# A change to a kernel

A Trainium2 kernel in raw Bass. Each change is traced through the code before it is run; then its result is given, and at the end why.

## The inputs

From the reference program:

~~~python
kernel_name = 'mk_adaln_attn_ffn_d1_seqx_r8_e46ab3'
~~~

The reference program's inputs, by name, type and shape:

~~~text
x: float32 [32, 32, 512]
itok_B_0_15: int32 [32]
L0_cond_weights: float32 [16, 32, 32]
L0_attn_wq: float32 [512, 4096]
L0_attn_wk: float32 [512, 1024]
L0_attn_wv: float32 [512, 1024]
L0_attn_wo: float32 [4096, 512]
L0_cond2_weights: float32 [16, 32, 32]
L0_ffn_qweight: float32 [512, 512]
L0_ffn_weight_scale: float32 []
L0_ffn_bias: float32 [512]
~~~

## The kernel

This version passes the check below. Parts that the changes do not touch are left out, as marked.

~~~python
from contextlib import ExitStack
import numpy as np
import concourse.bass as bass
from concourse import mybir
F32 = mybir.dt.float32
F32R = mybir.dt.float32r
BF16 = mybir.dt.bfloat16
I32 = mybir.dt.int32
ALU = mybir.AluOpType
ACT = mybir.ActivationFunctionType
AX_X = mybir.AxisListType.X
P = 128
BATCH, T, HID = 32, 32, 512
HEADS, KV, HD = 32, 8, 128
CONDS = 16
REP = HEADS // KV
ROWS = BATCH * T
TILES = ROWS // P
BPT = P // T
KC = HID // P
HALF = ROWS // 2
TPU = TILES // 2
BPU = HALF // T
ITEMS = 1 + REP
SCALE = 1.0 / float(np.sqrt(HD))
MASKED = -1.0e30
FP8_MAX = 448.0
EXP_BITS = 0x7F800000
HALF_BIT = 0x00400000
SHIFT = float(2 ** 20)
LEAST = 1.5 * 2.0 ** 14
C_SVAL, C_CSEL, C_BLOCK, C_COS, C_SIN, C_IDENT, C_TRI = 0, 4, 36, 40, 72, 104, 232
C_FIRST = C_COS
C_WIDTH = C_TRI + T
V_LATE = 4
V_SLOTS = 4
BY_POOL = (1, 3)
BIAS_ROWS = 33
SOFT_STEPS = 7
PRODUCTS = 7
SUMS = 7
SUM_PRODUCT = (2, 3, 4, 5, 5, 6, 7)
ITEM_SUM = (3, 5, 6, 7)
# ... lines 44 to 65 left out
def build(nc, x, itok, conds, wq, wk, wv, wo, qweight, w_scale, bias, consts, v_mem, out):
    with ExitStack() as ctx:
        def sb(name, shape, dt=F32, area=ctx):
            return area.enter_context(nc.sbuf_tensor(name, shape, dt))
        def sem(name):
            return ctx.enter_context(nc.semaphore(name))
# ... lines 72 to 80 left out
        with ExitStack() as products:
            hT_hi = sb("hT_hi", [P, KC, ROWS], F32R, products)
            hT_lo = sb("hT_lo", [P, KC, ROWS], F32R, products)
# ... lines 84 to 95 left out
            with ExitStack() as steady:
                q_rot = sb("q_rot", [P, 2, REP, HALF], F32, steady)
                k_rot = sb("k_rot", [P, 2, HALF], F32, steady)
                q_swap = [sb(f"q_swap{i}", [P, HALF], F32, steady) for i in range(2)]
                first_p, second_u, third_u = (sb(n, [P, HALF], F32, steady) for n in ("first_p", "second_u", "third_u"))
# ... lines 101 to 109 left out
                v_st = [sb(f"v_st{i}", [P, TPU, HD], F32, steady) for i in range(2)]
                wq_hi = sb("wq_hi", [P, PRODUCTS, 2, HD], F32R, steady)
                wq_lo = sb("wq_lo", [P, PRODUCTS, 2, HD], F32R, steady)
                wk_hi = sb("wk_hi", [P, KC, HD], F32R, steady)
                wk_lo = sb("wk_lo", [P, KC, HD], F32R, steady)
                wo_hi = sb("wo_hi", [P, REP, HID], F32R, steady)
                wo_lo = sb("wo_lo", [P, REP, HID], F32R, steady)
                raw_q = sb("raw_q", [P, 2, KC, 2 * HD], F32, steady)
                raw_k = sb("raw_k", [P, KC, HD], F32, steady)
                raw_o = sb("raw_o", [P, REP, HID], F32, steady)
        w8 = sb("w8", [P, KC, HID], BF16)
        wT = sb("wT", [P, KC, HID], BF16)
        y8 = sb("y8", [P, TILES, HID], BF16)
        raw_w8 = sb("raw_w8", [P, KC, HID])
        y_kept = sb("y_kept", [P, TPU, HID])
        y_divs = sb("y_divs", [P, TILES, HID])
        o2_hi = sb("o2_hi", [P, TPU, REP * P], F32R)
        o2_lo = sb("o2_lo", [P, TPU, REP * P], F32R)
        wo7_hi = sb("wo7_hi", [P, REP, HID], F32R)
        wo7_lo = sb("wo7_lo", [P, REP, HID], F32R)
        bank = [ctx.enter_context(nc.psum_tensor(f"bank{i}", [P, 512], F32)) for i in range(8)]
        a_ps, b_ps, c_ps, d_ps, e_ps, spare_ps = bank[0:6]
        product_ps = [a_ps, b_ps, c_ps, d_ps, b_ps, c_ps, e_ps]
        item_ps = [d_ps, b_ps, c_ps, e_ps, a_ps]
        k_ps = a_ps
        o_ps = [c_ps, d_ps, spare_ps, e_ps]
        o2_ps = [b_ps, c_ps, d_ps, e_ps]
        s_ps = [spare_ps, a_ps]
        w_ps = bank[6:8]
        h_ps = bank[0:3]
        sel_ps = [bank[3], bank[4], bank[5], bank[7]]
        v_ps = bank[6:8]
        y_ps = [spare_ps, a_ps, spare_ps, a_ps, b_ps, c_ps, d_ps, e_ps]
        wT_ps = [spare_ps, a_ps]
        f_ps = [spare_ps, a_ps, bank[6], bank[7], b_ps, c_ps, d_ps, e_ps]
        dma_const, dma_cond, dma_cond_w, dma_ffn = (sem(n) for n in ("dma_const", "dma_cond", "dma_cond_w", "dma_ffn"))
        dma_x = [sem(f"dma_x{i}") for i in range(TILES // 2)]
        dma_wv = [sem(f"dma_wv{i}") for i in range(2)]
        dma_v = [sem(f"dma_v{i}") for i in range(V_SLOTS)]
        dma_vst = [sem(f"dma_vst{i}") for i in range(2)]
# ... lines 150 to 152 left out
        tok_step, sel_lhs, sel_mm, wbd_done, wbd2_done = (sem(n) for n in ("tok_step", "sel_lhs", "sel_mm", "wbd_done", "wbd2_done"))
        h_mm, h_lo_done, h_kept = sem("h_mm"), sem("h_lo_done"), sem("h_kept")
        t_full_done, t_hi_done, t_lo_done = sem("t_full_done"), sem("t_hi_done"), sem("t_lo_done")
        wv_hi_done, wv_lo_done, v_mm, v_copied = sem("wv_hi_done"), sem("wv_lo_done"), sem("v_mm"), sem("v_copied")
        w_summed, wq_hi_done, wq_lo_done, wk_hi_done, wk_lo_done = (
            sem(n) for n in ("w_summed", "wq_hi_done", "wq_lo_done", "wk_hi_done", "wk_lo_done"))
        wo_hi_done, wo_lo_done = sem("wo_hi_done"), sem("wo_lo_done")
        prod_mm, key_mm, first_kept, sum_done = sem("prod_mm"), sem("key_mm"), sem("first_kept"), sem("sum_done")
        swap_done, rope_cos, rope_mul, rope_done = sem("swap_done"), sem("rope_cos"), sem("rope_mul"), sem("rope_done")
        scores_mm, s_turned, soft_step, exp_done = sem("scores_mm"), sem("s_turned"), sem("soft_step"), sem("exp_done")
        pv_mm, o_hi_done, o_lo_done, wo_mm, acc_done = (sem(n) for n in ("pv_mm", "o_hi_done", "o_lo_done", "wo_mm", "acc_done"))
# ... lines 164 to 193 left out
        right = [(hT_hi[:, 0:2, half_rows[0]], hT_lo[:, 0:2, half_rows[0]]), (t_hi[:, 1], t_lo[:, 1]), (t_hi[:, 2], t_lo[:, 2]),
                 (hT_hi[:, 2:4, half_rows[0]], hT_lo[:, 2:4, half_rows[0]]), (t_hi[:, 0], t_lo[:, 0]), (t_hi[:, 3], t_lo[:, 3]),
                 (hT_hi[:, 2:4, half_rows[1]], hT_lo[:, 2:4, half_rows[1]])]
        item_row = [0, 1, 0, 1]
        item_head = [0, 1, 1, 0]
        bias_row = raw_k[0:BIAS_ROWS].rearrange("p c n -> p (c n)")
        bias_sc = k_rot[0:BIAS_ROWS, 0, :]
        bias_parts = wk_hi[0:BIAS_ROWS].rearrange("p c n -> p (c n)")
        y_div = lambda t: y_divs[:, t, :]
        y_exp = lambda t: wv_raw[1][:, t, :] if t < TPU else raw_o[:, t - TPU, :]
        f_div = y_exp
        f_keep = second_u[:]
        y_t = lambda t: y_kept[:, t, :] if t < TPU else y_ps[t][:]
        y_sum = [flat(p_tr), flat(s_nat[0])]
        tmp_scaled = [second_u[:], third_u[:]]
        tmp_sum = first_p[:]
        def left_part(h, i):
            a11, a12 = raw_q[:, h, 0:2, 0:HD], raw_q[:, h, 2:4, 0:HD]
            a22 = raw_q[:, h, 2:4, HD:2 * HD]
            return (a11, w_sum[:, 1], w_sum[:, 2], a12, w_sum[:, 0], a22, w_sum[:, 3])[i]
        def item_out(h, k):
            return k_rot[:, h, :] if k == 4 else q_rot[:, item_row[k], 2 * h + item_head[k], :]
        def unit_of(g, h):
            return (g - 2, 1) if h == 0 else (g - 1, 0)
        late = range(2 * TILES - V_LATE, 2 * TILES)
        block = ctx.enter_context(nc.Block())
        @block.sync
        def _(sp):
            sp.dma_start(tok_i[:], itok.unsqueeze(0).broadcast_to([P, BATCH])).then_inc(dma_cond, 16)
            sp.dma_start(cst[:, 0:C_FIRST], consts[:, 0:C_FIRST]).then_inc(dma_cond, 16)
            sp.dma_start(wcond[:], cond_v).then_inc(dma_cond_w, 16)
            for t in range(0, TILES, 2):
                sp.dma_start(xacc[:, t:t + 2, :], x_rows[t:t + 2].rearrange("t p h -> p t h")).then_inc(dma_x[t // 2], 16)
                if t == 2:
                    sp.dma_start(wv_raw[0], wv_v[:, :, 0:512]).then_inc(dma_wv[0], 16)
            sp.dma_start(cst[:, C_FIRST:C_WIDTH], consts[:, C_FIRST:C_WIDTH]).then_inc(dma_const, 16)
            sp.dma_start(wsc[:], w_scale.broadcast_to([P, 1])).then_inc(dma_const, 16)
# ... lines 231 to 233 left out
            def store_values(i):
                n, t = divmod(i, TILES)
                sp.wait_ge(v_copied, i + 1)
                sp.dma_start(v_mem[t, :, n * 512:(n + 1) * 512], v_slot[i % V_SLOTS]).then_inc(dma_v[i % V_SLOTS], 16)
            def load_pair(g, h):
                sp.dma_start(raw_q[:, h], wq_v[:, :, bass.ds((2 * g + h) * 2 * HD, 2 * HD)]).then_inc(dma_q[h], 16)
            def load_values(g, r):
                sp.dma_start(v_st[r][:], v_rows[:, r * TPU:(r + 1) * TPU, bass.ds(g * HD, HD)]).then_inc(dma_vst[r], 16)
# ... lines 242 to 249 left out
            def half(g, h, last):
                n = 2 * g + h
                if not (isinstance(g, int) and g == KV - 1):
                    sp.wait_ge(wq_lo_done, PRODUCTS * (n + 1))
                    load_pair(g + 1, h)
                    if h == 0:
                        sp.wait_ge(wk_lo_done, g + 1)
                        sp.dma_start(raw_k[:], wk_v[:, :, bass.ds((g + 1) * HD, HD)]).then_inc(dma_k, 16)
                if h == 0 and not (isinstance(g, int) and g < 2):
                    sp.wait_ge(wo_lo_done, (g - 1) * REP)
                    sp.dma_start(raw_o[:], wo_v[:, bass.ds((g - 1) * REP, REP), :]).then_inc(dma_o, 16)
                if not (isinstance(g, int) and n < 2):
                    if not (isinstance(g, int) and n < 4):
                        sp.wait_ge(pv_mm, BPT * (n - 3))
                    load_values(g - 1, h)
            half(0, 0, None)
            store_values(late[0])
            store_values(late[1])
            half(0, 1, None)
            store_values(late[2])
            store_values(late[3])
            for i in range(V_SLOTS):
                sp.wait_ge(dma_v[i], 16 * (2 * TILES // V_SLOTS))
            half(1, 0, None)
            half(1, 1, (0, 0))
            with sp.Fori(2, KV - 1) as g:
                half(g, 0, unit_of(g, 0))
                half(g, 1, unit_of(g, 1))
            half(KV - 1, 0, unit_of(KV - 1, 0))
            half(KV - 1, 1, unit_of(KV - 1, 1))
            sp.wait_ge(key_mm, 2 * KV)
            sp.dma_start(raw_w8[:], qw_v).then_inc(dma_ffn, 16)
            sp.wait_ge(wk_lo_done, KV)
            sp.dma_start(bias_row, bias.unsqueeze(0).broadcast_to([BIAS_ROWS, HID])).then_inc(dma_ffn, 16)
            sp.wait_ge(wo_lo_done, (KV - 1) * REP)
            sp.dma_start(raw_o[:], wo_v[:, (KV - 1) * REP:KV * REP, :]).then_inc(dma_o, 16)
            for r in range(2):
                sp.wait_ge(pv_mm, BPT * (2 * (KV - 2) + r + 1))
                load_values(KV - 1, r)
            for t in range(TILES):
                if t in BY_POOL:
                    sp.wait_ge(result_pool, BY_POOL.index(t) + 1)
                else:
                    sp.wait_ge(result, t + 1 - sum(p < t for p in BY_POOL))
                sp.dma_start(out_rows[t], xacc[:, t, :]).then_inc(dma_out, 16)
            sp.wait_ge(dma_out, 16 * TILES)
        @block.gpsimd
        def _(pool):
            def sum_weights(g, h):
                n = 2 * g + h
                pool.wait_ge(dma_q[h], 16 * (g + 1))
                if isinstance(g, int) and n == 0:
                    pool.wait_ge(h_mm, TILES)
                else:
                    pool.wait_ge(wq_lo_done, PRODUCTS * n)
                a11, a12 = raw_q[:, h, 0:2, 0:HD], raw_q[:, h, 2:4, 0:HD]
                a21, a22 = raw_q[:, h, 0:2, HD:2 * HD], raw_q[:, h, 2:4, HD:2 * HD]
                pool.tensor_tensor(w_sum[:, 0], a21, a22, ALU.add).then_inc(w_summed, 1)
                pool.tensor_tensor(w_sum[:, 2], a11, a21, ALU.subtract).then_inc(w_summed, 1)
                pool.wait_ge(w_summed, 4 * n + 1)
                pool.tensor_tensor(w_sum[:, 1], w_sum[:, 0], a11, ALU.subtract).then_inc(w_summed, 1)
                pool.wait_ge(w_summed, 4 * n + 3)
                pool.tensor_tensor(w_sum[:, 3], a12, w_sum[:, 1], ALU.subtract).then_inc(w_summed, 1)
            def q_low(g, h, i):
                n = PRODUCTS * (2 * g + h) + i
                pool.wait_ge(wq_hi_done, n + 1)
                pool.tensor_tensor(wq_lo[:, i], left_part(h, i), wq_hi[:, i].bitcast(F32), ALU.subtract).then_inc(wq_lo_done, 1)
            def k_low(g):
                pool.wait_ge(wk_hi_done, g + 1)
                pool.tensor_tensor(wk_lo[:], raw_k[:], wk_hi[:].bitcast(F32), ALU.subtract).then_inc(wk_lo_done, 1)
            def wo_low(g, h, lo):
                pool.wait_ge(wo_hi_done, g * REP + h + 1)
                hi = wo7_hi if lo is wo7_lo else wo_hi
                pool.tensor_tensor(lo[:, h, :], raw_o[:, h, :], hi[:, h, :].bitcast(F32), ALU.subtract).then_inc(wo_lo_done, 1)
            def rope_add(g, h, k):
                n = 5 * (2 * g + h) + k
                pool.wait_ge(rope_mul, n + 1)
                pool.tensor_tensor(item_out(h, k), item_out(h, k), q_swap[(h + k) % 2][:], ALU.add).then_inc(rope_done, 1)
            for c in range(KC):
                pool.wait_ge(wv_hi_done, c + 1)
                pool.tensor_tensor(wo_lo[:, c, :], raw_o[:, c, :], wo_hi[:, c, :].bitcast(F32), ALU.subtract).then_inc(wv_lo_done, 1)
            for c in range(KC):
                pool.wait_ge(wv_hi_done, KC + c + 1)
                pool.tensor_tensor(o_lo[:, c, :], wv_raw[1][:, c, :], o_hi[:, c, :].bitcast(F32), ALU.subtract).then_inc(wv_lo_done, 1)
            k_low(0)
            sum_weights(0, 0)
            for i in range(PRODUCTS):
                q_low(0, 0, i)
            def half(g, h, split_wo=None):
                follow = (g, 1) if h == 0 else (g + 1, 0)
                more = not (isinstance(g, int) and g == KV - 1 and h == 1)
                if more:
                    sum_weights(*follow)
                if split_wo is not None:
                    for head in range(REP):
                        wo_low(split_wo, head, wo_lo)
                if more:
                    for i in range(4):
                        q_low(*follow, i)
                for k in range(5):
                    rope_add(g, h, k)
                if more:
                    for i in range(4, PRODUCTS):
                        q_low(*follow, i)
                    if h == 1:
                        k_low(g + 1)
            half(0, 0)
            half(0, 1)
            half(1, 0)
            half(1, 1, split_wo=0)
            with pool.Fori(2, KV - 1) as g:
                half(g, 0)
                half(g, 1, split_wo=g - 1)
            half(KV - 1, 0)
            half(KV - 1, 1, split_wo=KV - 2)
            for head in range(REP):
                wo_low(KV - 1, head, wo7_lo)
            for i, t in enumerate(BY_POOL):
                pool.wait_ge(f_back, i + 1)
                pool.tensor_tensor(xacc[:, t, :], f_div(t), xacc[:, t, :], ALU.add).then_inc(result_pool, 1)
        @block.scalar
        def _(act):
            def h_high(t):
                act.wait_ge(h_mm, t + 1)
                act.activation(hT_hi[:, :, t * P:(t + 1) * P], h_ps[t % 3][:].rearrange("p (c r) -> p c r", c=KC), ACT.Copy)
            def h_keep(t):
                act.activation(h_full[:, :, t * P:(t + 1) * P], h_ps[t % 3][:].rearrange("p (c r) -> p c r", c=KC),
                               ACT.Copy).then_inc(h_kept, 1)
            def wv_high(c):
                n = c // KC
                act.wait_ge(dma_wv[n], 16)
                act.activation(wv_hi[n][:, c % KC, :], wv_raw[n][:, c % KC, :], ACT.Copy).then_inc(wv_hi_done, 1)
            def t_high(i):
                act.wait_ge(t_full_done, i + 1)
                slot = (0, 2, 1, 3)[i]
                act.activation(t_hi[:, slot], t_full[:, slot], ACT.Copy).then_inc(t_hi_done, 1)
            wv_high(0)
            for t in range(2):
# ... lines 388 to 397 left out
            act.wait_ge(dma_const, 32)
            act.activation(ident_bf[:], ident, ACT.Copy).then_inc(const_done, 1)
            def q_high(g, h, i):
                n = 2 * g + h
                if i in (0, 3, 5):
                    act.wait_ge(dma_q[h], 16 * (g + 1))
                else:
                    act.wait_ge(w_summed, 4 * n + (0, 3, 2, 0, 1, 0, 4)[i])
                if not (isinstance(g, int) and n == 0):
                    act.wait_ge(prod_mm, PRODUCTS * (n - 1) + i + 1)
                act.activation(wq_hi[:, i], left_part(h, i), ACT.Copy).then_inc(wq_hi_done, 1)
            def k_high(g):
                act.wait_ge(dma_k, 16 * (g + 1))
                if not (isinstance(g, int) and g == 0):
                    act.wait_ge(key_mm, 2 * g)
                act.activation(wk_hi[:], raw_k[:], ACT.Copy).then_inc(wk_hi_done, 1)
            def wo_high(g, hi):
                act.wait_ge(dma_o, 16 * (g + 1))
                if isinstance(g, int) and g == 0:
                    act.wait_ge(v_mm, TILES)
                elif hi is wo7_hi:
                    act.wait_ge(scores_mm, 2 * KV)
                else:
                    act.wait_ge(wo_mm, 2 * TPU * g)
                for head in range(REP):
                    act.activation(hi[:, head, :], raw_o[:, head, :], ACT.Copy).then_inc(wo_hi_done, 1)
            def swap(g, h, k):
                n = 5 * (2 * g + h) + k
                if k == 4:
                    act.wait_ge(key_mm, 2 * g + h + 1)
                else:
                    act.wait_ge(sum_done, SUMS * (2 * g + h) + ITEM_SUM[k])
                if not (isinstance(g, int) and n < 2):
                    act.wait_ge(rope_done, n - 1)
                ps, dst = item_ps[k], q_swap[(h + k) % 2]
                act.activation(dst[0:P // 2, :], ps[P // 2:P, :], ACT.Copy)
                act.activation(dst[P // 2:P, :], ps[0:P // 2, :], ACT.Copy).then_inc(swap_done, 1)
            def keep_first(g, h):
                act.wait_ge(prod_mm, PRODUCTS * (2 * g + h) + 1)
                act.activation(first_p[:], a_ps[:], ACT.Copy).then_inc(first_kept, 1)
            def exponent(g, r):
                u = 2 * g + r
                act.wait_ge(soft_step, SOFT_STEPS * u + 3)
                if isinstance(g, int) and u == 0:
                    act.wait_ge(dma_v[2], 16 * (2 * TILES // V_SLOTS))
                act.activation(s_exp[:], s_nat[r][:], ACT.Exp, scale=SCALE).then_inc(exp_done, 1)
            def o_high(g, r, b, ps=o_ps, hi=o_hi):
                u = 2 * g + r
                act.wait_ge(pv_mm, BPT * u + b + 1)
                act.activation(by_batch(hi, b), by_tile(ps[b]), ACT.Copy).then_inc(o_hi_done, 1)
            k_high(0)
            for i in range(PRODUCTS):
                q_high(0, 0, i)
                if i < 4:
                    t_high(i)
            def half(g, h, last=None, soft=None, split_wo=None):
                follow = (g, 1) if h == 0 else (g + 1, 0)
                more = not (isinstance(g, int) and g == KV - 1 and h == 1)
                if last is not None:
                    o_high(*last, 0)
                    o_high(*last, 1)
                keep_first(g, h)
                if last is not None:
                    o_high(*last, 2)
                    o_high(*last, 3)
                if split_wo is not None:
                    wo_high(split_wo, wo_hi)
                if soft is not None:
                    exponent(*soft)
                if more:
                    for i in range(4):
                        q_high(*follow, i)
                swap(g, h, 0)
                swap(g, h, 1)
                if more:
                    q_high(*follow, 4)
                swap(g, h, 2)
                if more:
                    q_high(*follow, 5)
                swap(g, h, 3)
                if more:
                    q_high(*follow, 6)
                swap(g, h, 4)
                if more and h == 1:
                    k_high(g + 1)
            half(0, 0)
            half(0, 1)
            half(1, 0, soft=(0, 0))
            half(1, 1, last=(0, 0), soft=(0, 1), split_wo=0)
            with act.Fori(2, KV - 1) as g:
                half(g, 0, last=(g - 2, 1), soft=(g - 1, 0))
                half(g, 1, last=(g - 1, 0), soft=(g - 1, 1), split_wo=g - 1)
            half(KV - 1, 0, last=(KV - 3, 1), soft=(KV - 2, 0))
            half(KV - 1, 1, last=(KV - 2, 0), soft=(KV - 2, 1), split_wo=KV - 2)
            for b in range(BPT):
                o_high(KV - 2, 1, b, o2_ps, o2_hi)
            wo_high(KV - 1, wo7_hi)
            exponent(KV - 1, 0)
            def scale_w8(c):
                act.wait_ge(dma_ffn, 16)
                if c >= 2:
                    act.wait_ge(w8_step, 3 * (c - 1))
                act.activation(tmp_scaled[c % 2], raw_w8[:, c, :], ACT.Copy, scale=SHIFT).then_inc(w8_scaled, 1)
            scale_w8(0)
            scale_w8(1)
# ... lines 503 to 508 left out
            def y_copy(t):
                act.wait_ge(y_mm, t + 1)
                act.activation(y_t(t), y_ps[t][:], ACT.Copy).then_inc(y_copied, 1)
            act.wait_ge(wo_mm, TPU * (2 * KV - 2))
            for b in range(BPT):
# ... lines 514 to 516 left out
            for n in range(2):
                act.wait_ge(wT_mm, n + 1)
                src = wT_ps[n][:].bitcast(BF16).rearrange("p (a c o) -> p a c o", a=2, c=KC)
                for i in range(2):
                    dst = wT[:, 2 * i:2 * (i + 1), 2 * n * P:2 * (n + 1) * P].rearrange("p c (a o) -> p a c o", a=2)
                    act.activation(dst, src[:, :, 2 * i:2 * (i + 1), :], ACT.Copy).then_inc(wT_done, 1)
            for t in range(TILES):
                if t == 0:
                    act.wait_ge(tail_vec, 4)
                act.activation(y_div(t), y_t(t), ACT.Copy, scale=col[:, 1:2]).then_inc(y_div_done, 1)
                if t == 1:
                    act.wait_ge(tail_vec, 5)
                if t > 0:
                    act.activation(y_exp(t), y_t(t), ACT.Copy, scale=col[:, 2:3]).then_inc(y_exp_done, 1)
                if t == 1:
                    act.wait_ge(bias_done, 1)
                    act.activation(bias_parts, bias_sc, ACT.Copy).then_inc(bias_hi_done, 1)
            act.wait_ge(f_amax, 1)
            act.activation(f_keep, f_ps[0][:], ACT.Copy).then_inc(f_kept, 1)
            act.wait_ge(tail_vec, 9)
            def f_divide(t):
                act.activation(f_div(t), f_keep if t == 0 else f_ps[t][:], ACT.Copy,
                               scale=col[:, 9:10]).then_inc(f_div_done, 1)
            for t in range(TILES):
                f_divide(t)
                b = {BY_POOL[0] + 2: BY_POOL[0], BY_POOL[1] + 1: BY_POOL[1]}.get(t)
                if b is not None:
                    act.wait_ge(f_clip, b + 1)
                    act.activation(f_div(b), f_div(b), ACT.Copy, scale=col[:, 7:8]).then_inc(f_back, 1)
        @block.tensor
        def _(pe):
            def raise_clock(count):
                for _ in range(count):
                    pe.matmul(bank[7][:], warm[:, 0:P], warm[:], start=True, stop=True)
            pe.wait_ge(warm_done, 1)
            raise_clock(11)
            def select(i):
                pe.wait_ge(sel_lhs, i + 1)
                if i == 0:
                    pe.wait_ge(dma_cond_w, 16)
                for part in range(2):
                    for k in range(4):
                        mm = pe.matmul(sel_ps[i][:, part * 64:(part + 1) * 64], selectors[:, i, k, part * BPT:(part + 1) * BPT, :],
                                       wcond[:, k, :], start=(k == 0), stop=(k == 3))
                mm.then_inc(sel_mm, 1)
            def mix(t):
                pe.wait_ge(wbd_done, t // 2 + 1)
                pe.wait_ge(dma_x[t // 2], 16)
                if t >= 3:
                    pe.wait_ge(h_lo_done, t - 2)
                for c in range(KC):
                    mm = pe.matmul(h_ps[t % 3][:, c * P:(c + 1) * P], xacc[:, t, c * P:(c + 1) * P],
                                   wbd1[:, t, :, :], start=True, stop=True)
                mm.then_inc(h_mm, 1)
            def values(i):
                n, t = divmod(i, TILES)
                hi, lo = wv_hi[n], wv_lo[n]
                if n == 1 and t == 0:
                    pe.wait_ge(wv_lo_done, 2 * KC)
                if i == 0:
                    pe.wait_ge(wbd2_done, TILES // 2)
                pe.wait_ge(h_lo_done, t + 1)
                if i >= 2:
                    pe.wait_ge(v_copied, i - 1)
                rows = slice(t * P, (t + 1) * P)
                for c in range(KC):
                    if i == 0:
                        pe.wait_ge(wv_lo_done, c + 1)
                    pe.matmul(v_ps[i % 2][:], hT_hi[:, c, rows], hi[:, c, :], start=(c == 0), stop=False)
                    pe.matmul(v_ps[i % 2][:], hT_hi[:, c, rows], lo[:, c, :], start=False, stop=False)
                    mm = pe.matmul(v_ps[i % 2][:], hT_lo[:, c, rows], hi[:, c, :], start=False, stop=(c == KC - 1))
                mm.then_inc(v_mm, 1)
# ... lines 589 to 603 left out
            mix(7)
            for i in range(TPU, 2 * TILES - V_LATE):
                values(i)
            def three_pass(dst, pairs):
                n = len(pairs)
                for i, ((l_hi, l_lo), (r_hi, r_lo)) in enumerate(pairs):
                    pe.matmul(dst, l_hi, r_hi, start=(i == 0), stop=False)
                    pe.matmul(dst, l_hi, r_lo, start=False, stop=False)
                    mm = pe.matmul(dst, l_lo, r_hi, start=False, stop=(i == n - 1))
                return mm
            def product(g, h, i):
                pe.wait_ge(wq_lo_done, PRODUCTS * (2 * g + h) + i + 1)
                r_hi, r_lo = right[i]
                three_pass(product_ps[i][:], [((wq_hi[:, i, c, :], wq_lo[:, i, c, :]), (r_hi[:, c, :], r_lo[:, c, :]))
                                              for c in range(2)]).then_inc(prod_mm, 1)
            def pair(g, h, last):
                n = 2 * g + h
                if isinstance(g, int) and n == 0:
                    pe.wait_ge(t_lo_done, 4)
                else:
                    pe.wait_ge(rope_cos, 5 * n)
                    if h == 0:
                        pe.wait_ge(s_turned, 2 * g)
                product(g, h, 0)
                product(g, h, 1)
                if last is not None:
                    u = 2 * last[0] + last[1]
                    pe.wait_ge(o_lo_done, BPT * u + 1)
                product(g, h, 2)
                if last is not None:
                    pe.wait_ge(o_lo_done, BPT * u + 2)
                product(g, h, 3)
                pe.wait_ge(sum_done, SUMS * n + 1)
                product(g, h, 4)
                pe.wait_ge(sum_done, SUMS * n + 2)
                product(g, h, 5)
                if last is not None:
                    pe.wait_ge(o_lo_done, BPT * u + 4)
                product(g, h, 6)
            def key(g, h):
                pe.wait_ge(wk_lo_done, g + 1)
                pe.wait_ge(first_kept, 2 * g + h + 1)
                three_pass(k_ps[:], [((wk_hi[:, c, :], wk_lo[:, c, :]), (hT_hi[:, c, half_rows[h]], hT_lo[:, c, half_rows[h]]))
                                     for c in range(KC)]).then_inc(key_mm, 1)
            def scores(g, r):
                if r == 0:
                    pe.wait_ge(rope_done, 5 * (2 * g + 2))
                for j in range(TPU):
                    for b in range(BPT):
                        cols = slice((j * BPT + b) * T, (j * BPT + b + 1) * T)
                        mm = pe.matmul(s_ps[r][T * b:T * (b + 1), j * P:(j + 1) * P], k_rot[:, r, cols], q_rot[:, r, :, cols],
                                       start=True, stop=True)
                mm.then_inc(scores_mm, 1)
            def attend(g, r, ps=o_ps):
                u = 2 * g + r
                pe.wait_ge(dma_vst[r], 16 * (g + 1))
                pe.wait_ge(soft_step, SOFT_STEPS * (u + 1))
                for j in range(TPU):
                    for b in range(BPT):
                        own = slice(T * b, T * (b + 1))
                        mm = pe.matmul(ps[b][:, j * P:(j + 1) * P], v_st[r][own, j, :], p_tr[own, j * REP:(j + 1) * REP, :],
                                       start=True, stop=True)
                        if j == TPU - 1:
                            mm.then_inc(pv_mm, 1)
            def project_out(g, r, j, left=(o_hi, o_lo), weights=(wo_hi, wo_lo)):
                n = TPU * (2 * g + r) + j
                if j == 0:
                    pe.wait_ge(wo_lo_done, REP * (g + 1))
                    pe.wait_ge(o_lo_done, BPT * (2 * g + r + 1))
                if isinstance(g, int) and n < 2:
                    pe.wait_ge(v_copied, 2 * TILES)
                else:
                    pe.wait_ge(acc_done, n - 1)
                three_pass(w_ps[j % 2][:],
                           [((left[0][:, j, h * P:(h + 1) * P], left[1][:, j, h * P:(h + 1) * P]),
                             (weights[0][:, h, :], weights[1][:, h, :])) for h in range(REP)]).then_inc(wo_mm, 1)
            def half(g, h, last=None, fill=()):
                n = 2 * g + h
                if last is not None:
                    pe.wait_ge(rope_cos, 5 * n)
                    if h == 0:
                        pe.wait_ge(s_turned, 2 * g)
                    attend(*last)
                pair(g, h, last)
                key(g, h)
                for i in fill:
                    values(i)
                if last is not None:
                    project_out(*last, 0)
                    project_out(*last, 1)
                    project_out(*last, 2)
                if h == 1:
                    scores(g, 0)
                    scores(g, 1)
                if last is not None and not (isinstance(g, int) and n == 2 * KV - 1):
                    project_out(*last, 3)
            half(0, 0, fill=late[0:2])
            half(0, 1, fill=late[2:4])
            half(1, 0)
            half(1, 1, last=(0, 0))
# ... lines 704 to 708 left out
            def mix2(t):
                pe.wait_ge(acc_done, TPU * 2 * (KV - 1) + t + 1)
                if t in (2, 3):
                    pe.wait_ge(y_copied, t - 1)
                for c in range(KC):
                    mm = pe.matmul(y_ps[t][:, c * P:(c + 1) * P], xacc[:, t, c * P:(c + 1) * P],
                                   wbd2[:, t, :, :], start=True, stop=True)
                mm.then_inc(y_mm, 1)
            def turn_w8():
                pe.wait_ge(w8_step, 3 * KC)
                pe.wait_ge(const_done, 1)
                pe.wait_ge(y_copied, TPU)
                pe.wait_ge(y_amax, TPU)
                for c in range(KC):
                    dst = wT_ps[c // 2][:].bitcast(BF16)
                    for d in range(KC):
                        mm = pe.transpose(dst[:, (c % 2) * 512 + d * P:(c % 2) * 512 + (d + 1) * P],
                                          w8[:, c, d * P:(d + 1) * P], ident_bf[:])
                    if c % 2:
                        mm.then_inc(wT_mm, 1)
            pe.wait_ge(rope_cos, 5 * 2 * KV)
            attend(KV - 2, 1, o2_ps)
            project_out(KV - 2, 0, 3)
# ... lines 732 to 754 left out
            def spread_max(n):
                ps = w_ps[1] if n == 0 else f_ps[0]
                pe.wait_ge(tail_vec, 5 * n + 1)
                if n == 1:
                    pe.wait_ge(f_kept, 1)
                pe.matmul(ps[:, 0:P], col[:, 4 * n:4 * n + 1].broadcast_to([P, P]), ident,
                          start=True, stop=True).then_inc(tail_mm, 1)
            def hold_clock(dst, count):
                for _ in range(count):
                    pe.matmul(dst, w8[:, 0, 0:P], w8[:, 0, :], start=True, stop=True)
# ... lines 765 to 785 left out
        def _(dve):
# ... lines 787 to 798 left out
            def select_pair(i):
                eq_b = tok_eq[:, :, 2 * i * BPT:2 * (i + 1) * BPT].unsqueeze(3).broadcast_to([P, 4, 2 * BPT, T])
                dve.tensor_tensor(selectors[:, i], eq_b, csel_b, ALU.mult).then_inc(sel_lhs, 1)
            def spread_blocks(i, w):
                src = sel_ps[i][:, 0:2 * 64].rearrange("p (t w d) -> p t w d", w=2, d=T)[:, :, w, :]
                dst = (wbd1 if w == 0 else wbd2)[:, 2 * i:2 * i + 2]
                return dve.tensor_tensor(dst, src.unsqueeze(2).broadcast_to([P, 2, BPT, T]), block_b, ALU.mult)
            def spread_first(i):
                dve.wait_ge(sel_mm, i + 1)
                spread_blocks(i, 0).then_inc(wbd_done, 1)
            def h_low(t):
                dve.wait_ge(h_kept, t + 1)
                cols = slice(t * P, (t + 1) * P)
                dve.tensor_tensor(hT_lo[:, :, cols], h_ps[t % 3][:].rearrange("p (c r) -> p c r", c=KC),
                                  hT_hi[:, :, cols].bitcast(F32), ALU.subtract).then_inc(h_lo_done, 1)
            def v_copy(i):
                dve.wait_ge(v_mm, i + 1)
                if i >= V_SLOTS:
                    dve.wait_ge(dma_v[i % V_SLOTS], 16 * (i // V_SLOTS))
                dve.tensor_copy(v_slot[i % V_SLOTS], v_ps[i % 2][:]).then_inc(v_copied, 1)
            def t_sum(i):
                r0, r1 = half_rows
                if i == 0:
                    dve.wait_ge(h_kept, TILES)
                elif i >= 2:
                    dve.wait_ge(t_full_done, (0, 0, 1, 3)[i])
                slot = (0, 2, 1, 3)[i]
                a, b = ((h_full[:, 0:2, r1], h_full[:, 0:2, r0]), (h_full[:, 2:4, r1], h_full[:, 0:2, r1]),
                        (h_full[:, 2:4, r1], t_full[:, 0]), (t_full[:, 1], h_full[:, 2:4, r0]))[i]
                dve.tensor_tensor(t_full[:, slot], a, b, ALU.subtract).then_inc(t_full_done, 1)
            def t_low(i):
                dve.wait_ge(t_hi_done, i + 1)
                slot = (0, 2, 1, 3)[i]
                dve.tensor_tensor(t_lo[:, slot], t_full[:, slot], t_hi[:, slot].bitcast(F32), ALU.subtract).then_inc(t_lo_done, 1)
            select_pair(0)
            select_pair(1)
# ... lines 835 to 860 left out
            def block_sum(g, h, step):
                n = 2 * g + h
                dve.wait_ge(prod_mm, PRODUCTS * n + SUM_PRODUCT[step])
                if step == 0:
                    dve.wait_ge(first_kept, n + 1)
                    op = dve.tensor_tensor(second_u[:], b_ps[:], first_p[:], ALU.add)
                elif step == 1:
                    dve.wait_ge(sum_done, SUMS * n + 1)
                    op = dve.tensor_tensor(third_u[:], c_ps[:], second_u[:], ALU.add)
                elif step == 2:
                    op = dve.tensor_tensor(d_ps[:], d_ps[:], first_p[:], ALU.add)
                elif step == 3:
                    dve.wait_ge(sum_done, SUMS * n + 2)
                    op = dve.tensor_tensor(second_u[:], b_ps[:], second_u[:], ALU.add)
                elif step == 4:
                    op = dve.tensor_tensor(b_ps[:], b_ps[:], third_u[:], ALU.add)
                elif step == 5:
                    op = dve.tensor_tensor(c_ps[:], third_u[:], c_ps[:], ALU.subtract)
                elif step == 6:
                    dve.wait_ge(sum_done, SUMS * n + 4)
                    op = dve.tensor_tensor(e_ps[:], e_ps[:], second_u[:], ALU.add)
                op.then_inc(sum_done, 1)
            def rope(g, h, k):
                n = 5 * (2 * g + h) + k
                b = (h + k) % 2
                dve.wait_ge(swap_done, n + 1)
                if not (isinstance(g, int) and g == 0):
                    dve.wait_ge(scores_mm, 2 * g)
                dve.tensor_tensor(by_t(item_out(h, k)), by_t(item_ps[k][:]), cos_b, ALU.mult).then_inc(rope_cos, 1)
                dve.tensor_tensor(by_t(q_swap[b][:]), by_t(q_swap[b][:]), sin_b, ALU.mult).then_inc(rope_mul, 1)
            def turn_scores(g, r):
                dve.wait_ge(scores_mm, 2 * g + r + 1)
                if not (isinstance(g, int) and g == 0):
                    dve.wait_ge(soft_step, SOFT_STEPS * (2 * g + r - 1))
                dve.transpose(flat(s_nat[r]), s_ps[r][:]).then_inc(s_turned, 1)
            def soft(g, r, step):
                u = 2 * g + r
                nat = s_nat[r]
                if step == 0:
                    dve.wait_ge(s_turned, u + 1)
                elif step != 3:
                    dve.wait_ge(soft_step, SOFT_STEPS * u + step)
# ... lines 903 to 923 left out
                op.then_inc(soft_step, 1)
            def o_low(g, r, b, ps=o_ps, hi=o_hi, lo=o_lo):
                u = 2 * g + r
                dve.wait_ge(o_hi_done, BPT * u + b + 1)
                dve.tensor_tensor(by_batch(lo, b), by_tile(ps[b]), by_batch(hi, b).bitcast(F32),
                                  ALU.subtract).then_inc(o_lo_done, 1)
            def accumulate(g, r, j):
                n = TPU * (2 * g + r) + j
                tile = r * TPU + j
                dve.wait_ge(wo_mm, n + 1)
                dve.tensor_tensor(xacc[:, tile, :], xacc[:, tile, :], w_ps[j % 2][:], ALU.add).then_inc(acc_done, 1)
            def half(g, h, last=None, weights=None, fill=()):
                def soft_part(*steps):
                    if weights is not None:
                        for step in steps:
                            soft(*weights, step)
                def add_out(j):
                    if last is not None:
                        accumulate(*last, j)
                soft_part(0, 1, 2)
                if last is not None:
                    for b in range(BPT):
                        o_low(*last, b)
                block_sum(g, h, 0)
                block_sum(g, h, 1)
                block_sum(g, h, 2)
                soft_part(3)
                block_sum(g, h, 3)
                soft_part(4)
                block_sum(g, h, 4)
                rope(g, h, 0)
                block_sum(g, h, 5)
                rope(g, h, 1)
                block_sum(g, h, 6)
                rope(g, h, 2)
                add_out(0)
                rope(g, h, 3)
                soft_part(5)
                rope(g, h, 4)
                for i in fill:
                    v_copy(i)
                add_out(1)
                soft_part(6)
                add_out(2)
                if h == 1:
                    turn_scores(g, 0)
                    turn_scores(g, 1)
                if not (isinstance(g, int) and 2 * g + h == 2 * KV - 1):
                    add_out(3)
            dve.wait_ge(dma_const, 32)
            half(0, 0, fill=late[0:2])
            half(0, 1, fill=late[2:4])
            half(1, 0, weights=(0, 0))
            half(1, 1, last=(0, 0), weights=(0, 1))
# ... lines 978 to 982 left out
            def round_w8(c):
                dve.wait_ge(w8_scaled, c + 1)
                scaled, plain = tmp_scaled[c % 2], raw_w8[:, c, :]
                dve.tensor_scalar(scaled.bitcast(I32), scaled.bitcast(I32), EXP_BITS, HALF_BIT,
                                  ALU.bitwise_and, ALU.bitwise_or).then_inc(w8_step, 1)
                dve.wait_ge(w8_step, 3 * c + 1)
                dve.scalar_tensor_tensor(out=tmp_sum, in0=scaled, scalar=LEAST, in1=plain, op0=ALU.max,
                                         op1=ALU.add).then_inc(w8_step, 1)
                dve.wait_ge(w8_step, 3 * c + 2)
                dve.scalar_tensor_tensor(out=w8[:, c, :], in0=scaled, scalar=LEAST, in1=tmp_sum, op0=ALU.max,
                                         op1=ALU.subtract).then_inc(w8_step, 1)
            def y_largest(t):
                dve.wait_ge(y_mm if t >= TPU else y_copied, t + 1)
                dve.tensor_reduce(y_max[:, t:t + 1], y_t(t), AX_X, ALU.max,
                                  apply_absolute_value=True).then_inc(y_amax, 1)
# ... lines 998 to 1036 left out
            def spread_largest(n, per_tile, ready):
                ps = w_ps[1] if n == 0 else f_ps[0]
                dve.wait_ge(ready, TILES)
                dve.tensor_reduce(col[:, 4 * n:4 * n + 1], per_tile[:], AX_X, ALU.max).then_inc(tail_vec, 1)
                dve.wait_ge(tail_mm, n + 1)
                dve.tensor_reduce(col[:, 4 * n:4 * n + 1], ps[:, 0:P], AX_X, ALU.max).then_inc(tail_vec, 1)
                dve.wait_ge(tail_vec, 5 * n + 2)
                return col[:, 4 * n:4 * n + 1]
# ... lines 1045 to 1050 left out
            def magic(t):
                if t > 0:
                    dve.wait_ge(y_exp_done, t)
                else:
                    dve.wait_ge(bias_step, 1)
                dve.tensor_scalar(y_exp(t).bitcast(I32), y_exp(t).bitcast(I32), EXP_BITS, HALF_BIT,
                                  ALU.bitwise_and, ALU.bitwise_or).then_inc(y8_magic, 1)
            def f_largest(t):
                dve.wait_ge(f_mm, t + 1)
                dve.tensor_reduce(f_max[:, t:t + 1], f_ps[t][:], AX_X, ALU.max,
                                  apply_absolute_value=True).then_inc(f_amax, 1)
# ... lines 1062 to 1097 left out
            def clip(t):
                dve.wait_ge(f_div_done, t + 1)
                dve.tensor_scalar(f_div(t), f_div(t), FP8_MAX, -FP8_MAX, ALU.min, ALU.max).then_inc(f_clip, 1)
            def add_back(t):
                dve.wait_ge(f_clip, t + 1)
                dve.scalar_tensor_tensor(out=xacc[:, t, :], in0=f_div(t), scalar=col[:, 7:8], in1=xacc[:, t, :],
                                         op0=ALU.mult, op1=ALU.add).then_inc(result, 1)
# ... lines 1105 to 1118 left out
_INS = ["x", "itok_B_0_15", "conditions", "L0_attn_wq", "L0_attn_wk", "L0_attn_wv", "L0_attn_wo",
        "L0_ffn_qweight", "L0_ffn_weight_scale", "L0_ffn_bias"]
def kernel(**inputs):
# ... lines 1122 to 1133 left out
    for name, a in arrays.items():
        args.append(nc.dram_tensor(name, a.shape, mybir.dt.from_np(a.dtype), kind="ExternalInput").ap())
    v_mem = nc.dram_tensor("values_0", (TILES, P, KV * HD), F32, kind="Internal").ap()
    out = nc.dram_tensor("out_0", (BATCH, T, HID), F32, kind="ExternalOutput").ap()
# ... lines 1138 to 1141 left out
~~~

## The check

Each version is built for the chip and then run in the instruction-level simulator with its race detector on. The run must end, and the outputs must be finite and agree with the reference within bounds. A version can fail by a data race, a semaphore race, a deadlock, NaN or inf, wrong values, a read of memory that it has not written, or a refusal by the build. The simulator fills memory that was never written with NaN and refuses most reads of bytes that still belong to an earlier tile.

## Change 1, to the kernel above

~~~diff
--- before.py
+++ after.py
@@ -129,9 +129,9 @@
         wo7_lo = sb("wo7_lo", [P, REP, HID], F32R)
         bank = [ctx.enter_context(nc.psum_tensor(f"bank{i}", [P, 512], F32)) for i in range(8)]
         a_ps, b_ps, c_ps, d_ps, e_ps, spare_ps = bank[0:6]
-        product_ps = [a_ps, b_ps, c_ps, d_ps, b_ps, c_ps, e_ps]
-        item_ps = [d_ps, b_ps, c_ps, e_ps, a_ps]
-        k_ps = a_ps
+        k_ps, one_ps = a_ps, bank[6]
+        product_ps = [one_ps, b_ps, c_ps, d_ps, b_ps, c_ps, e_ps]
+        item_ps = [k_ps, d_ps, b_ps, c_ps, e_ps]
         o_ps = [c_ps, d_ps, spare_ps, e_ps]
         o2_ps = [b_ps, c_ps, d_ps, e_ps]
         s_ps = [spare_ps, a_ps]
@@ -212,7 +212,7 @@
             a22 = raw_q[:, h, 2:4, HD:2 * HD]
             return (a11, w_sum[:, 1], w_sum[:, 2], a12, w_sum[:, 0], a22, w_sum[:, 3])[i]
         def item_out(h, k):
-            return k_rot[:, h, :] if k == 4 else q_rot[:, item_row[k], 2 * h + item_head[k], :]
+            return k_rot[:, h, :] if k == 0 else q_rot[:, item_row[k - 1], 2 * h + item_head[k - 1], :]
         def unit_of(g, h):
             return (g - 2, 1) if h == 0 else (g - 1, 0)
         late = range(2 * TILES - V_LATE, 2 * TILES)
@@ -277,7 +277,7 @@
                 half(g, 1, unit_of(g, 1))
             half(KV - 1, 0, unit_of(KV - 1, 0))
             half(KV - 1, 1, unit_of(KV - 1, 1))
-            sp.wait_ge(key_mm, 2 * KV)
+            sp.wait_ge(prod_mm, PRODUCTS * 2 * KV)
             sp.dma_start(raw_w8[:], qw_v).then_inc(dma_ffn, 16)
             sp.wait_ge(wk_lo_done, KV)
             sp.dma_start(bias_row, bias.unsqueeze(0).broadcast_to([BIAS_ROWS, HID])).then_inc(dma_ffn, 16)
@@ -341,18 +341,22 @@
                 if more:
                     sum_weights(*follow)
                 if split_wo is not None:
-                    for head in range(REP):
-                        wo_low(split_wo, head, wo_lo)
+                    wo_low(split_wo, 0, wo_lo)
+                    wo_low(split_wo, 1, wo_lo)
+                rope_add(g, h, 0)
+                if split_wo is not None:
+                    wo_low(split_wo, 2, wo_lo)
+                    wo_low(split_wo, 3, wo_lo)
                 if more:
                     for i in range(4):
                         q_low(*follow, i)
-                for k in range(5):
+                for k in range(1, 5):
                     rope_add(g, h, k)
                 if more:
+                    if h == 1:
+                        k_low(g + 1)
                     for i in range(4, PRODUCTS):
                         q_low(*follow, i)
-                    if h == 1:
-                        k_low(g + 1)
             half(0, 0)
             half(0, 1)
             half(1, 0)
@@ -411,7 +415,7 @@
                 if not (isinstance(g, int) and g == 0):
                     act.wait_ge(key_mm, 2 * g)
                 act.activation(wk_hi[:], raw_k[:], ACT.Copy).then_inc(wk_hi_done, 1)
-            def wo_high(g, hi):
+            def wo_high(g, hi, heads=range(REP)):
                 act.wait_ge(dma_o, 16 * (g + 1))
                 if isinstance(g, int) and g == 0:
                     act.wait_ge(v_mm, TILES)
@@ -419,14 +423,16 @@
                     act.wait_ge(scores_mm, 2 * KV)
                 else:
                     act.wait_ge(wo_mm, 2 * TPU * g)
-                for head in range(REP):
+                for head in heads:
                     act.activation(hi[:, head, :], raw_o[:, head, :], ACT.Copy).then_inc(wo_hi_done, 1)
             def swap(g, h, k):
                 n = 5 * (2 * g + h) + k
-                if k == 4:
+                if isinstance(g, int) and n == 0:
+                    act.wait_ge(t_lo_done, 4)
+                if k == 0:
                     act.wait_ge(key_mm, 2 * g + h + 1)
                 else:
-                    act.wait_ge(sum_done, SUMS * (2 * g + h) + ITEM_SUM[k])
+                    act.wait_ge(sum_done, SUMS * (2 * g + h) + ITEM_SUM[k - 1])
                 if not (isinstance(g, int) and n < 2):
                     act.wait_ge(rope_done, n - 1)
                 ps, dst = item_ps[k], q_swap[(h + k) % 2]
@@ -434,7 +440,7 @@
                 act.activation(dst[P // 2:P, :], ps[0:P // 2, :], ACT.Copy).then_inc(swap_done, 1)
             def keep_first(g, h):
                 act.wait_ge(prod_mm, PRODUCTS * (2 * g + h) + 1)
-                act.activation(first_p[:], a_ps[:], ACT.Copy).then_inc(first_kept, 1)
+                act.activation(first_p[:], one_ps[:], ACT.Copy).then_inc(first_kept, 1)
             def exponent(g, r):
                 u = 2 * g + r
                 act.wait_ge(soft_step, SOFT_STEPS * u + 3)
@@ -453,33 +459,32 @@
             def half(g, h, last=None, soft=None, split_wo=None):
                 follow = (g, 1) if h == 0 else (g + 1, 0)
                 more = not (isinstance(g, int) and g == KV - 1 and h == 1)
+                if split_wo is not None:
+                    wo_high(split_wo, wo_hi, range(0, 2))
                 if last is not None:
-                    o_high(*last, 0)
-                    o_high(*last, 1)
+                    for b in range(BPT):
+                        o_high(*last, b)
+                swap(g, h, 0)
                 keep_first(g, h)
-                if last is not None:
-                    o_high(*last, 2)
-                    o_high(*last, 3)
                 if split_wo is not None:
-                    wo_high(split_wo, wo_hi)
+                    wo_high(split_wo, wo_hi, range(2, 4))
                 if soft is not None:
                     exponent(*soft)
                 if more:
                     for i in range(4):
                         q_high(*follow, i)
-                swap(g, h, 0)
                 swap(g, h, 1)
+                swap(g, h, 2)
                 if more:
                     q_high(*follow, 4)
-                swap(g, h, 2)
+                swap(g, h, 3)
                 if more:
                     q_high(*follow, 5)
-                swap(g, h, 3)
+                swap(g, h, 4)
                 if more:
                     q_high(*follow, 6)
-                swap(g, h, 4)
-                if more and h == 1:
-                    k_high(g + 1)
+                    if h == 1:
+                        k_high(g + 1)
             half(0, 0)
             half(0, 1)
             half(1, 0, soft=(0, 0))
@@ -618,12 +623,11 @@
                                               for c in range(2)]).then_inc(prod_mm, 1)
             def pair(g, h, last):
                 n = 2 * g + h
-                if isinstance(g, int) and n == 0:
+                if isinstance(g, int) and n < 4:
                     pe.wait_ge(t_lo_done, 4)
+                    pe.wait_ge(v_copied, min(2 * TILES - V_LATE + 2 * n, 2 * TILES))
                 else:
-                    pe.wait_ge(rope_cos, 5 * n)
-                    if h == 0:
-                        pe.wait_ge(s_turned, 2 * g)
+                    pe.wait_ge(acc_done, TPU * (2 * last[0] + last[1]) - 1)
                 product(g, h, 0)
                 product(g, h, 1)
                 if last is not None:
@@ -642,7 +646,13 @@
                 product(g, h, 6)
             def key(g, h):
                 pe.wait_ge(wk_lo_done, g + 1)
-                pe.wait_ge(first_kept, 2 * g + h + 1)
+                if isinstance(g, int) and 2 * g + h == 0:
+                    pe.wait_ge(h_kept, TILES)
+                    pe.wait_ge(h_lo_done, TILES)
+                else:
+                    pe.wait_ge(rope_cos, 5 * (2 * g + h))
+                    if h == 0:
+                        pe.wait_ge(s_turned, 2 * g)
                 three_pass(k_ps[:], [((wk_hi[:, c, :], wk_lo[:, c, :]), (hT_hi[:, c, half_rows[h]], hT_lo[:, c, half_rows[h]]))
                                      for c in range(KC)]).then_inc(key_mm, 1)
             def scores(g, r):
@@ -684,8 +694,10 @@
                     if h == 0:
                         pe.wait_ge(s_turned, 2 * g)
                     attend(*last)
+                key(g, h)
                 pair(g, h, last)
-                key(g, h)
+                if last is not None or fill:
+                    pe.wait_ge(first_kept, n + 1)
                 for i in fill:
                     values(i)
                 if last is not None:
@@ -944,6 +956,7 @@
                 if last is not None:
                     for b in range(BPT):
                         o_low(*last, b)
+                rope(g, h, 0)
                 block_sum(g, h, 0)
                 block_sum(g, h, 1)
                 block_sum(g, h, 2)
@@ -951,15 +964,14 @@
                 block_sum(g, h, 3)
                 soft_part(4)
                 block_sum(g, h, 4)
-                rope(g, h, 0)
+                rope(g, h, 1)
                 block_sum(g, h, 5)
-                rope(g, h, 1)
+                rope(g, h, 2)
                 block_sum(g, h, 6)
-                rope(g, h, 2)
+                rope(g, h, 3)
                 add_out(0)
-                rope(g, h, 3)
+                rope(g, h, 4)
                 soft_part(5)
-                rope(g, h, 4)
                 for i in fill:
                     v_copy(i)
                 add_out(1)
~~~

### Trace

1. The hunks in order.
 - Banks: product 0 moves from `a_ps` (bank 0) to `one_ps` (bank 6, also `w_ps[0]` and `v_ps[0]`). The key stays in `a_ps` and becomes item 0.
 - `item_out`: k=0 is `k_rot`; the others use k-1.
 - SP: the `raw_w8` load waits on `prod_mm` 112 instead of `key_mm` 16.
 - Pool: `rope_add` 0 sits between wo heads 1 and 2; `k_low` precedes `q_low` 4 to 6.
 - ACT: `wo_high` is split; `swap` is renumbered with a `t_lo_done` wait; `keep_first` reads bank 6; `swap` 0 comes before `keep_first`.
 - PE: `pair` and `key` get new waits, `key` goes before `pair`, and `first_kept` is waited after the pair.
 - DVE: `rope` 0 goes before the block sums; the rest shift.

2. Item numbering. `item_ps = [k, d, b, c, e]` meets `ITEM_SUM[k - 1]` = 3, 5, 6, 7. Sum steps 2, 4, 5, 6 write d, b, c, e, which make `sum_done` 3, 5, 6, 7. `item_row[k - 1]` and `item_head[k - 1]` give the same destinations as before. Swap buffer `(h + k) % 2` has the parity of n = 5(2g+h)+k, so `rope_done >= n - 1` means item n-2, the last user of that buffer, is finished.

3. Bank 6 in the first halves. Does product 0 meet the value matmuls there? At n=0 `pair` waits `v_copied` min(12, 16) = 12, so values 0 to 11 are out of banks 6 and 7. `values(12)` then writes bank 6, but only after `pe.wait_ge(first_kept, n + 1)`. At n=1 the wait is 14 and at n=2 and 3 it is 16, each covering the preceding fill. DVE makes copies 12 and 13 in its half 0 after `rope` 4. Their matmuls follow pair 0 and key 0 only, so no wait points forward.

4. Half n=2 has neither `last` nor `fill`, so no `first_kept` wait follows its pair. Could product 0 of n=3 overwrite bank 6 unread? `key(1,1)` waits `rope_cos` 15. That needs `block_sum` 0 of n=2, which waited `first_kept` 3. Ordered.

5. Bank 6 with the output projection. n=3 projects unit 0 (indices 0 to 3, banks 6, 7, 6, 7) after `first_kept` 4. At n=4 `last` is unit 1, so the pair waits `acc_done` 4·1-1 = 3: indices 0 to 2 have been read, and index 3 is in bank 7. A middle half, n=9, has u=6: it waits 23, and index 22 was the last in bank 6. The final half, n=15, has u=12: it waits 47, and index 46 was last. Accumulates 0 to 2 are issued in the previous DVE half, so the wait can be met. `keep_first` on ACT and `accumulate` on DVE therefore never share bank 6. The PE loop calls are left out; the printed ACT loop has the same `last` units.

6. Bank 0. Key n overwrites the previous key item and, at h=0, the scores of r=1. `rope_cos` 5n covers the item: the cosine product waits `swap_done`, so both readers are finished. `s_turned` 2g covers the scores. At n=0 bank 0 is `h_ps[0]`; `h_kept` 8 and `h_lo_done` 8 cover both readers and also the `hT_hi` and `hT_lo` contents. `scores(g,1)` writes bank 0 after `rope_done` 5(2g+2), past the key item.

7. Banks b, c, d, e. The pair no longer waits `rope_cos` itself, but the key before it does on the same in-order queue. The Trainium skill's PSUM page states that matmuls start and complete in program order. At n=0 banks 1 and 2 are `h_ps[1:3]`, covered by the same key waits. `attend` fills c, d, spare and e; products 2, 3 and 6 keep their `o_lo_done` 1, 2 and 4 waits, and b and bank 6 are not in `o_ps`.

8. Early writes at n=0. Item 0 now depends only on the key, not on the products. Can `q_swap[0]` or `k_rot` land on `h_full` or `t_full`, whose placement is left out? `act.wait_ge(t_lo_done, 4)` precedes the swap, and `rope` 0 waits `swap_done` 1, so the last `t_full` read comes first. `first_p` is written only after product 0, which has its own `t_lo_done` wait. Values 12 to 15 still read their weights, but `k_rot` was already written before those matmuls in the old order.

9. WAR on `first_p`. `keep_first` of n+1 follows product 0 of n+1, behind key n+1's wait for `rope_cos` 5(n+1). DVE had to run `block_sum` 2 before issuing those later ropes. `k_rot` and `q_rot` writes still wait `scores_mm` 2g.

10. Weight buffers. `k_high(g+1)` waits `key_mm` 2(g+1), now reached near the start of half (g,1), and `k_low` waits `wk_hi_done` g+2, so `wk_lo` is free when rewritten. `k_low` before `q_low` 4 to 6: `k_high` follows `q_high` 6, which needs product 6 of the current half; that product uses lows from the previous Pool half. No circle.

11. Split `wo_high`. In half (g,1) heads 0 and 1 wait `wo_mm` 8(g-1), meaning units through 2g-3, all projected in PE half 2g. For g=1 the wait is `v_mm` 8. Counts per head remain `g*REP + h + 1`. PE's first projection needs `wo_lo_done` 4g, hence Pool's `rope_add` 0. That needs DVE `rope` 0, ACT `swap` 0 and `key_mm`, all ahead of the projection.

12. A full half for deadlock.
 - PE: attend, key, pair. ACT: two wo heads, four `o_high` (need attend), `swap` 0 (needs key), `keep_first` (product 0), the other heads, exponent (soft 0 to 2), then `q_high` 0 to 3.
 - DVE: soft 0 to 2, `o_low`, `rope` 0, sums.
 - Pool: two wo lows, `rope_add` 0, two more, `q_low` 0 to 3.
 - `swap` 2 needs `rope_add` 0; `swap` 3 needs `rope_add` 1, which follows `q_low` 0 to 3, and their `q_high` come before `swap` 1. `swap` 4 needs `rope_add` 2 and sum 7. `add_out(0)` before `rope` 4 needs only the pair, `first_kept` and the wo lows.
 Every edge points backward. The bodies of soft steps are partly left out; steps 5 and 6 keep their order and 5 moves only past `rope` 4.

13. End. `raw_w8` lies over `hT_lo`. Its last readers are key(7,1), then products through 6; `prod_mm` 112 follows all of them, where `key_mm` 16 would now come too early. `o2_hi` and `o2_ps` are reached only after `rope_cos` 80, past every product and item. `wo7_hi` waits `scores_mm` 16, also past the pair. ACT's `tmp_scaled` writes come after the `pv_mm` waits of the final attend, so `second_u` and `third_u` are spent.

14. Legality. The copy from bank 6 has the same shape and dtype as before, and ACT may read PSUM. `min` sees only integers because it is under `isinstance(g, int)`. The `else` branch subscripts `last` only from n=4 on, where a unit is given.

15. Nothing found stands. The riskiest new access is product 0 writing bank 6 beside the projection's accumulates, and `pe.wait_ge(acc_done, TPU * (2 * last[0] + last[1]) - 1)` closes it exactly, with `first_kept` closing the other direction. The remaining risk is in placements and PE loop lines left out. The forecast is that this version passes.

Verdict before the run: it passes the check (chance of passing: 88 in 100).

### Result

The version passed the check. It also gave the right result on a Trainium2 chip.

## Why change 1 passed

A near version failed with a data race:

~~~text
RaceCondition: Single-core race (core 0)
WRITE(raw_w8) without proper synchronization with prior op READ(hT_lo) which is PE instruction #2099, but this WRITE is only synchronized with PE instructions through #2097. The current op is SDMA packets on HWDGE queue of SP (qSPDynamicHW) engines 0,1,2,3,4,5,6,7,8,9,10,11,12,13,14,15 (#72 on engine 0).
Prior Instruction I-2721 :  PE Matmult out=[dt.float32@bank6_set:[[512, 128], [1, 512]]] in=[dt.float32r@hT_lo_set:[[4096, 128], [1, 512]], dt.float32r@wq_hi_set:[[1792, 128], [1, 128]]] start_tensor_calc=False stop_tensor_calc=False tile_size=(128, 128) tile_position=(0, 0) 
[cut]
~~~

From that version to this one:

~~~diff
--- before.py
+++ after.py
@@ -278,5 +278,5 @@
             half(KV - 1, 0, unit_of(KV - 1, 0))
             half(KV - 1, 1, unit_of(KV - 1, 1))
-            sp.wait_ge(key_mm, 2 * KV)
+            sp.wait_ge(prod_mm, PRODUCTS * 2 * KV)
             sp.dma_start(raw_w8[:], qw_v).then_inc(dma_ffn, 16)
             sp.wait_ge(wk_lo_done, KV)
~~~

The easiest place to break was the load of `raw_w8`. After the `products` area closes, `w8`, `wT` and `y8` take 4096 + 4096 + 8192 = 16384 bytes per partition, the size of `hT_hi`. `raw_w8` therefore covers the first 8192 bytes of `hT_lo`, chunks 0 and 1.

This change issues `key(g, h)` before `pair(g, h, last)`, so `key_mm` 16 no longer marks the end of the `hT_lo` reads. Product 0 of the last pair still reads `hT_lo[:, 0:2, half_rows[0]]`. The line `sp.wait_ge(prod_mm, PRODUCTS * 2 * KV)` waits for 7·16 = 112, which covers all of them.

The near version kept `sp.wait_ge(key_mm, 2 * KV)`, and its message shows the gap. The write of `raw_w8` is synchronized with PE only through #2097, and #2099 is a Matmult into bank 6 reading `hT_lo` and `wq_hi`. That fits product 0's second matmul, with #2097 likely the last of the key. The old kernel ran the key after the pair, so `key_mm` 16 was enough there.

The rule comes from the code and the message. Another new hazard, bank 6 beside the projection, is kept by `acc_done` 4u-1 before product 0 and by `first_kept` before the projection.

The trace in hindsight. The forecast was right. Step 13 decided it: `prod_mm` 112 follows all the readers, and `key_mm` 16 "would now come too early", the latter confirmed by the near run. It stated that `raw_w8` lies over `hT_lo` without adding up the bytes; the sizes above and the message bear it out.

Step 8 has a false ground: "`k_rot` was already written before those matmuls in the old order". In the old order both `rope` 4, through `key_mm` 1, and `values(12)` merely followed key 0, with nothing ordering one against the other.

Two smaller slips change nothing. Step 11 has the units through 2g-3 "all projected in PE half 2g"; only unit 2g-3 is, and the earlier ones were projected in earlier halves, unit 0 in half n=3 for instance. Step 13 speaks of the "final attend": the `pv_mm` waits before `scale_w8(0)` are those of `attend(KV - 2, 1, o2_ps)`, which is not the last attend but does follow `rope_cos` 80.

Steps 3, 5 and 12 rested partly on left-out PE, DVE and soft lines. The passing run settles those doubts and the placement doubt for the simulator; the chip run gave the right result.

To carry over. When one matmul group is moved ahead of another on the tensor queue, recheck every wait that used the moved group's semaphore to mean that a shared operand is spent, above all a DMA load into a buffer laid over it.
